# A change to a kernel

A Trainium2 kernel in raw Bass. Each change is traced through the code before it is run; then its result is given, and at the end why.

## The inputs

From the reference program:

~~~python
kernel_name = 'mk_gnn_resnorm_d1_gnn_r16_466f2a'
~~~

The reference program's inputs, by name, type and shape:

~~~text
x: float32 [3125, 128]
src: int32 [100000]
dst: int32 [100000]
edge_type_5: int32 [100000]
L0_gnn_W_Q: float32 [5, 8, 128, 16]
L0_gnn_W_K: float32 [5, 8, 128, 16]
L0_gnn_W_V: float32 [5, 8, 128, 16]
L0_gnn_attn_bias: float32 [5, 8]
L0_gnn_out_proj_w: float32 [128, 128]
L0_gnn_out_proj_b: float32 [128]
L0_gnn_ln_gamma: float32 [128]
L0_gnn_ln_beta: float32 [128]
~~~

## The kernel

This version passes the check below. Parts that the changes do not touch are left out, as marked.

~~~python
import concourse.bass as bass
from concourse import mybir
from contextlib import ExitStack
N = 3125
E = 100000
R = 5
H = 8
D = 16
C = 128
NB = 25
NQ = 196
HQ = 98
NT = 4 * NQ
KEYS = N * R
DUP_ROW = KEYS + 128
ROWS = 16128
QW = C + H
AW = C + H
NEG = -1.0e9
FAR = -1.0e30
EPS = 1e-5
SPAN = 24
SLOTS = 64
LC = H + 1
LAG = 22
KR = 26
OR = 24
PF = 3
SEEK = 500
# ... lines 30 to 33 left out
ALU = mybir.AluOpType
ACT = mybir.ActivationFunctionType
AX = mybir.AxisListType
def first_quad(b):
    return max(8 * b - 2, 0)
def last_quad(b):
    return min(8 * b + 9, NQ - 1)
def last_block(q):
    return min((16 * q + 58) // 128, NB - 1)
class Own:
    def __init__(self, sems, inc, per):
        self.sems = sems
        self.inc = inc
        self.per = per
    def wait(self, eng, turn):
        n = len(self.sems)
        if n == 1:
            eng.wait_ge(self.sems[0], (turn + 1) * (self.inc * self.per))
        else:
            eng.wait_ge(self.sems[turn % n], (turn // n + 1) * self.inc * self.per)
    def wait_all(self, eng, times):
        for t in range(max(times - len(self.sems), 0), times):
            self.wait(eng, t)
    def end(self, ins, i):
        sem = self.sems[0] if len(self.sems) == 1 else self.sems[i % len(self.sems)]
        for one in ins if isinstance(ins, list) else [ins]:
            one.then_inc(sem, self.inc)
class Counted:
    def __init__(self, sem, per):
        self.sem = sem
        self.per = per
        self.values = []
    def wait(self, eng, turn):
        eng.wait_ge(self.sem, self.values[turn])
    def wait_all(self, eng, times):
        self.wait(eng, times - 1)
    def end(self, ins, i):
        for one in ins if isinstance(ins, list) else [ins]:
            one.then_inc(self.sem, 1)
class Queues:
    def __init__(self, nc, ctx, parent=None):
        self.nc = nc
        self.ctx = ctx
        self.parent = parent
        self.steps = dict(parent.steps) if parent else {}
        names = ("scalar", "vector", "gpsimd", "tensor")
        self.tick = parent.tick if parent else ctx.enter_context(nc.semaphore("tick"))
        self.counts = parent.counts if parent else {k: ctx.enter_context(nc.semaphore("n_" + k)) for k in names}
        self.count = {}
        self.lists = {"sync": [], "scalar": [], "vector": [], "gpsimd": [], "tensor": []}
    def step(self, eng, name, inc, rolled):
        if name in self.steps:
            return
        inc, n, per = (*inc, 1)[:3] if isinstance(inc, tuple) else (inc, 1, 1)
        if inc == 1 and not rolled:
            self.steps[name] = Counted(self.counts[eng], per)
        else:
            self.steps[name] = Own([self.ctx.enter_context(self.nc.semaphore(f"s_{name}_{k}")) for k in range(n)],
                                   inc, per)
    def loop(self, count, body, rolled):
        for eng, name, inc, _, _ in body:
            self.step(eng, name, inc, rolled)
        for key in self.lists:
# ... lines 97 to 101 left out
            else:
                for i in range(count):
                    for _, name, inc, after, emit in mine:
                        fixed = [a if len(a) == 3 else (a[0], i + a[1]) for a in after]
                        self.lists[key].append((i, name, fixed, lambda e, i=i, emit=emit: emit(e, i)))
    def once(self, eng, name, inc, after, emit):
        self.step(eng, name, inc, False)
        self.lists[eng].append((-1, name, after, lambda e: emit(e, 0)))
    def at(self, eng, name, inc, turn, after, emit):
        self.step(eng, name, inc, False)
        self.lists[eng].append((turn, name, after, emit))
    def number(self):
        self.count = dict(self.parent.count) if self.parent else dict.fromkeys(self.lists, 0)
        for key, entries in self.lists.items():
            for turn, name, *_ in entries:
                if turn is not None and isinstance(self.steps[name], Counted):
                    one = self.steps[name]
                    self.count[key] += one.per
                    assert turn in (-1, len(one.values)), (name, turn, len(one.values))
                    one.values.append(self.count[key])
    def turn(self, eng, mine, i, key):
        for _, name, _, after, emit in mine:
            for a in after:
                if len(a) == 3:
                    self.steps[a[0]].wait_all(eng, a[2])
                elif a[1] == 0 or not isinstance(i, int) or i + a[1] >= 0:
                    self.steps[a[0]].wait(eng, i + a[1])
            if key == "gpsimd":
                eng.sem_inc(self.tick, 1)
            self.steps[name].end(emit(eng, i), i)
    def emit(self, key, eng):
        for entry in self.lists[key]:
            if entry[0] is None:
                _, mine, count = entry
                self.turn(eng, mine, 0, key)
                with eng.Fori(1, count) as i:
                    self.turn(eng, mine, i, key)
                continue
            turn, name, after, emit = entry
            for a in after:
                if len(a) == 3:
                    self.steps[a[0]].wait_all(eng, a[2])
                elif a[1] >= 0:
                    self.steps[a[0]].wait(eng, a[1])
            self.steps[name].end(emit(eng), max(turn, 0))
class Region:
    def __init__(self, ap):
        self.ap = ap
        self.off = 0
    def take(self, shape, dt=F32, parts=128):
        n = 1
        for k in shape:
            n *= k
        words = n if dt not in (BF16,) else (n + 1) // 2
        a = self.ap[0:parts, self.off:self.off + words]
        self.off += words
        if dt != F32:
            a = a.bitcast(dt)
        names = "abcde"[:len(shape)]
        if len(shape) > 1:
            a = a.rearrange(f"p ({' '.join(names)}) -> p {' '.join(names)}",
                            **{m: k for m, k in zip(names, shape)})
        return a
def build(nc, x, src, dst, typ, wq, wk, wv, bias, wo, bo, gamma, beta, out):
    ctx = ExitStack()
    with ctx:
        def sb(name, shape, dt=F32):
            return ctx.enter_context(nc.sbuf_tensor(name, shape, dt))
        def ps(name, shape, dt=F32):
            return ctx.enter_context(nc.psum_tensor(name, shape, dt))
        KV = nc.dram_tensor("KVtab", [NB * 640, 2 * C], F32).ap()
        QT = nc.dram_tensor("Qtab", [NB * 640, QW], F32).ap()
        MX = nc.dram_tensor("MXtab", [ROWS, H], F32).ap()
        ACC = nc.dram_tensor("ACCtab", [ROWS, AW], F32).ap()
        CT = nc.dram_tensor("Ctab", [NB * 640, 48], BF16).ap()
        LB = [nc.dram_tensor(f"Ltab{b}", [(last_quad(b) - first_quad(b) + 1) * 512, LC], F32).ap() for b in range(NB)]
        ring = sb("ring", [128, KR * 4 * 2 * C])
        pool = sb("pool", [128, 11776])
        xs = sb("xs", [128, NB, C])
        aggT = sb("aggT", [128, NB * 128 + 32])
        hb = sb("hb", [128, 5, C])
        keyf = sb("keyf", [128, NT])
        kvi = sb("kvi", [128, NT], U32)
        relk = sb("relk", [128, NT], BF16)
        reln = sb("reln", [128, NT], BF16)
        woT = sb("woT", [128, C])
        bb = sb("bb", [128, R, H])
        bob = sb("bob", [128, C])
        gab = sb("gab", [128, C])
        beb = sb("beb", [128, C])
        ident = sb("ident", [128, 128])
        identb = sb("identb", [128, 128], BF16)
        pid = sb("pid", [128, 1])
        nk = sb("nk", [128, R, NB])
        io32 = sb("io32", [128, 32], BF16)
        strel = sb("strel", [128, NB], U32)
        n0i = sb("n0i", [1, NQ], I32)
        kbi = sb("kbi", [1, NQ], I32)
        flag = sb("flag", [1, 1], I32)
        pp = [ps(f"pp{i}", [128, 512]) for i in range(8)]
        early = Region(pool[:, :])
        xT = early.take([NB * 128])
        W = early.take([3, R, C])
# ... lines 205 to 213 left out
        ft = temp.take([2, 512], F32, HQ)
        junk = natd.bitcast(F32)[:, :, 0:576]
        far5 = temp.take([2, 2], I32, 100)
        far5f = temp.take([2, 2], F32, 100)
        cmp1 = temp.take([NB, 200])
        woS = temp.take([C])
        tri = sb("tri", [128, 128])
        rows = temp.take([NB, SEEK], I32)
        rowsf = rows.bitcast(F32)
        nf = temp.take([NB])
        cnt = temp.take([NB])
        qi = temp.take([NB], U32)
        cnt2 = temp.take([NB])
        stf = temp.take([NB])
        n0f = temp.take([NQ])
        t4 = temp.take([NQ, 4])
        viol = temp.take([4], F32, HQ)
        v196 = temp.take([NQ])
        lim6 = temp.take([NQ])
        v25 = temp.take([2, NB])
        tot = temp.take([8])
        ones = temp.take([1])
        base = temp.take([NB])
        q = Queues(nc, ctx)
        once, loop = q.once, q.loop
        once("gpsimd", "id0", 1, [], lambda e, i: e.memset(ident[:, :], 0.0))
        once("gpsimd", "id", 1, [("id0", None, 1)], lambda e, i: e.affine_select(
            out=ident[:, :], in_=ident[:, :], compare_op=ALU.not_equal, fill=1.0, base=0,
            pattern=[[-1, 128]], channel_multiplier=1))
        once("gpsimd", "tri0", 1, [], lambda e, i: e.memset(tri[:, :], 1.0))
        once("gpsimd", "tri", 1, [("tri0", None, 1)], lambda e, i: e.affine_select(
            out=tri[:, :], in_=tri[:, :], compare_op=ALU.is_gt, fill=0.0, base=0,
            pattern=[[-1, 128]], channel_multiplier=1))
        once("gpsimd", "pid", 1, [], lambda e, i: e.iota(
            pid[:, :], [[0, 1]], base=0, channel_multiplier=1, allow_small_or_imprecise_dtypes=True))
        once("gpsimd", "nf", 1, [], lambda e, i: e.iota(
            nf[:, :], [[128, NB]], base=0, channel_multiplier=1, allow_small_or_imprecise_dtypes=True))
        once("gpsimd", "nk", 1, [], lambda e, i: e.iota(
            nk[:, :, :], [[1, R], [640, NB]], base=0, channel_multiplier=5, allow_small_or_imprecise_dtypes=True))
        once("gpsimd", "io32", 1, [], lambda e, i: e.iota(
            io32[:, :], [[1, 32]], base=0, channel_multiplier=0, allow_small_or_imprecise_dtypes=True))
        once("gpsimd", "base", 1, [], lambda e, i: e.iota(
            base[:, :], [[4096, NB]], base=0, channel_multiplier=0, allow_small_or_imprecise_dtypes=True))
        once("gpsimd", "ones", 1, [], lambda e, i: e.memset(ones[:, :], 1.0))
        edge = 0
        for b in range(NB):
            end = edge
            while end < NQ and last_block(end) == b:
                end += 1
            if end > edge:
                once("gpsimd", "lim6", 1, [], lambda e, i, a=edge, z=end, b=b: e.memset(
                    lim6[:, a:z], float(128 * (b + 1) - 26)))
            edge = end
        once("vector", "nz", 1, [], lambda e, i: e.memset(natd[:, :, :], N))
        once("vector", "nz", 1, [], lambda e, i: e.memset(nats[:, 1, :], 0))
        once("vector", "nz", 1, [], lambda e, i: e.memset(natt[:, 1, :], 0))
        once("vector", "xz", 1, [], lambda e, i: e.memset(xs[:, 24, :], 0.0))
        def window(c, n):
            v = dst[0:n * 512].rearrange("(r c) -> r c", c=512)
            return v
        once("sync", "nat", 16, [("nz", None, 3)], lambda e, i: e.dma_start(
            natd[0:98, 0, 0:512], dst[0:HQ * 512].rearrange("(r c) -> r c", c=512)))
# ... lines 276 to 295 left out
        NNAT = 14
# ... lines 297 to 344 left out
        def turned(m, c):
            return pp[2 * m + c][:, 0:4 * HQ].rearrange("p (j r) -> p r j", j=4)
        def place(t, c):
            return t[:, c * 4 * HQ:(c + 1) * 4 * HQ].rearrange("p (r j) -> p r j", j=4)
# ... lines 349 to 393 left out
        once("tensor", "wgo", 1, [("wl", None, 10), ("woT", None, 1)],
             lambda e, i: e.transpose(pp[7][:, 0:128], ident[:, :], ident[:, :]))
        def lift(e, b, out_, k, r0, r1):
            return e.matmul(out_, xT[:, b * 128:(b + 1) * 128],
                            W[:, k, r0:r1, :].rearrange("p r c -> p (r c)"), start=True, stop=True)
        def parts(ap):
            return ap.rearrange("p (r c) -> p r c", c=C)
# ... lines 401 to 462 left out
        def run(key, e):
            q.emit(key, e)
            q.steps["flag"].wait(e, 0)
            reg = e.alloc_register("way")
            e.reg_load(reg, flag[0:1, 0:1])
# ... lines 468 to 473 left out
            with e.Else():
                quick.emit(key, e)
                if key == "sync":
                    for name, n in quick.ends:
# ... lines 478 to 482 left out
        def _(e):
            run("sync", e)
        @block.scalar
        def _(e):
            run("scalar", e)
        @block.vector
        def _(e):
            run("vector", e)
        @block.gpsimd
        def _(e):
            run("gpsimd", e)
        @block.tensor
        def _(e):
            run("tensor", e)
def general(q, pp, v):
    once, loop = q.once, q.loop
    KV, QT, MX, ACC = v["KV"], v["QT"], v["MX"], v["ACC"]
    keyf, kvi, ident, tri, pid, aggT = (v[k] for k in ("keyf", "kvi", "ident", "tri", "pid", "aggT"))
    room = Region(v["ring"][:, :])
    def sb(name, shape, dt=F32):
        return room.take(shape[1:], dt)
    keyi = sb("g_keyi", [128, NT], U32)
    once("vector", "keyi", 1, [], lambda e, i: e.tensor_copy(keyi[:, :], keyf[:, :]))
    fillm = sb("fillm", [128, H])
    filla = sb("filla", [128, AW])
    kc = sb("g_kc", [128, 1])
    ki = sb("g_ki", [128, 1], U32)
    vi = sb("g_vi", [128, 1], U32)
    gkv = sb("g_kv", [128, 2 * C])
    gq = sb("g_q", [128, QW])
    gm = sb("g_m", [128, H])
    ga = sb("g_a", [128, AW])
    prod = sb("g_prod", [128, C])
    lg = sb("g_lg", [128, H])
    L = sb("g_L", [128, NT * H])
# ... lines 518 to 525 left out
    X = sb("g_X", [128, H, 128])
    mx = sb("g_mx", [128, H])
    ex = sb("g_ex", [128, H])
    EV = sb("g_EV", [128, AW])
    up = sb("g_up", [128, AW])
    KR, LB0, LB1, TT = pp[0][:, 0:128], pp[1], pp[2], pp[3][:, 0:AW]
    at = bass.ds
    def gather(buf, tab, idx):
        return lambda e, i: e.indirect_dma_start(buf[:, :], None, tab, bass.IndirectOffsetOnAxis(idx[:, 0:1], 0))
    def scatter(buf, tab, idx):
        return lambda e, i: e.indirect_dma_start(tab, bass.IndirectOffsetOnAxis(idx[:, 0:1], 0), buf[:, :], None)
    def row_of(col):
        return lambda e, i: e.matmul(KR, col[:, 0:1].broadcast_to([128, 128]), ident[:, :], start=True, stop=True)
    def spread(e, i):
        for h in range(H):
            last = e.matmul((LB0, LB1)[h // 4][:, (h % 4) * 128:(h % 4 + 1) * 128],
                            lg[:, h:h + 1].broadcast_to([128, 128]), ident[:, :], start=True, stop=True)
        return last
# ... lines 544 to 649 left out
def finish(q, pp, v):
    loop = q.loop
    xs, aggT, woT, bob, gab, beb, out = (v[k] for k in ("xs", "aggT", "woT", "bob", "gab", "beb", "out"))
    room = Region(v["pool"][:, :])
    res = room.take([NB, C])
    hb = room.take([2, C])
    st = room.take([2, 6])
    mv = room.take([2, 2])
    sd = room.take([2])
    epst = room.take([1])
    q.once("vector", "feps", 1, [], lambda e, i: e.memset(epst[:, :], EPS))
    def stats(p, src, before):
        return [
            ("vector", f"{p}bs", 1, before, lambda e, b: e.bn_stats(st[:, b % 2, :], src(b))),
            ("vector", f"{p}ba", 1, [(f"{p}bs", 0)], lambda e, b: e.bn_aggr(mv[:, b % 2, :], st[:, b % 2, :])),
            ("scalar", f"{p}sq", 1, [(f"{p}ba", 0), ("feps", None, 1)], lambda e, b: e.activation(
                sd[:, b % 2:b % 2 + 1], mv[:, b % 2, 1:2], ACT.Sqrt, bias=epst[:, 0:1])),
            ("vector", f"{p}rc", 1, [(f"{p}sq", 0)], lambda e, b: e.reciprocal(
                sd[:, b % 2:b % 2 + 1], sd[:, b % 2:b % 2 + 1])),
            ("vector", f"{p}nm", 1, [(f"{p}rc", 0)], lambda e, b: e.tensor_scalar(
                src(b), src(b), mv[:, b % 2, 0:1], sd[:, b % 2:b % 2 + 1], ALU.subtract, ALU.mult)),
        ]
# ... lines 672 to 688 left out
def fast(q, pp, v):
    q.ends = []
    at = q.at
    ring, xs, aggT, hb, keyf, kvi, relk, reln = (
        v[k] for k in ("ring", "xs", "aggT", "hb", "keyf", "kvi", "relk", "reln"))
    woT, bb, bob, gab, beb, identb, nk, io32, strel, n0i, kbi = (
        v[k] for k in ("woT", "bb", "bob", "gab", "beb", "identb", "nk", "io32", "strel", "n0i", "kbi"))
    pid, KV, QT, CT, LB, out = (v[k] for k in ("pid", "KV", "QT", "CT", "LB", "out"))
    kv = ring[:, :].rearrange("p (s j c) -> p s j c", s=KR, j=4)
    room = Region(v["pool"][:, :])
    ohr = room.take([OR, 4 * C], BF16)
    ohf = room.take([2, 4 * C])
    ab = room.take([2, 4 * C], BF16)
    X = room.take([R, H, SLOTS])
    prod = room.take([4 * C])
    av = room.take([2, 4 * C])
    assert room.off <= 11776
    sb = v["sb"]
    qwin = sb("qwin", [128, 3, C])
    cwin = sb("cwin", [128, 3, 48], BF16)
    ohn = sb("ohn", [128, 2, 4, 32])
    LR = sb("LR", [128, KR, 4, LC])
    lwin = sb("lwin", [128, 2, SLOTS * LC])
    pen = sb("pen", [128, R, SLOTS])
    mxs = sb("mxs", [128, R, H])
    m2 = sb("m2", [128, R, H])
    sm = sb("sm", [128, R, H])
    c16 = sb("c16", [128, R, 16])
    cres = sb("cres", [128, R, 16])
    cst = sb("cst", [128, 2, R, 3, 16], BF16)
    tt = sb("tt", [128, 2, 4, H])
    te = sb("te", [128, 2, 4, H])
    npid = sb("npid", [128, 1])
    one = sb("one", [128, 1])
    epst = sb("epst", [128, 1])
    st = sb("st", [128, 6])
    mv = sb("mv", [128, 2, 5, 2])
    sd = sb("sd", [128, 2, 5])
    PK = NB * 1
    at("vector", "npid", 1, 0, [("pid", None, 1)], lambda e: e.tensor_scalar(
        npid[:, :], pid[:, :], -1.0, None, ALU.mult))
    at("vector", "one", 1, 0, [], lambda e: e.memset(one[:, :], 1.0))
    at("vector", "eps", 1, 0, [], lambda e: e.memset(epst[:, :], EPS))
    at("vector", "az", 1, 0, [], lambda e: e.memset(aggT[:, :], 0.0))
    regs = {}
    def values(e, key, table, what, k):
        if k % 8 == 0 or (key, what) not in regs:
            base = k - k % 8
            n = min(8, NQ - base)
            if (key, what) not in regs:
                regs[key, what] = [e.alloc_register(f"{what}{m}") for m in range(8)]
            e.load(regs[key, what][:n], table[0:1, base:base + n])
        top = (N - 1) * (5 if table is kbi else 1)
        return e.snap(regs[key, what][k % 8], min_val=0, max_val=top)
    def gathers(k):
        def emit(e):
            return [e.indirect_dma_start(
                kv[:, k % KR, j, :], None, KV, bass.IndirectOffsetOnAxis(kvi[:, 4 * k + j:4 * k + j + 1], 0))
                for j in range(4)]
        at("gpsimd", "kv", (16, 6, 4), k, [("tabk", None, NB), ("kvi", None, 2), ("av", k - KR), ("prod", k - KR), ("kv", k - 6)]
           + ([("seekr", None, NB)] if k == 0 else []), emit)
    def spread(k):
        def emit(e):
            for j in range(4):
                last = e.matmul(pp[k % 2][:, j * C:(j + 1) * C],
                                relk[:, 4 * k + j:4 * k + j + 1].broadcast_to([128, 128]), identb[:, :],
                                start=True, stop=True)
            return last
        at("tensor", "bc", 1, k, [("relk", None, 1), ("pq0", None, NB), ("abs", k - 2)], emit)
        at("scalar", "abs", 1, k, [("bc", k), ("npid", 0), ("oh2", k - 2), ("tabq", None, NB)],
           lambda e: e.activation(ab[:, k % 2, :], pp[k % 2][:, :], ACT.Abs, bias=npid[:, 0:1]))
        at("scalar", "oh1", 1, k, [("abs", k), ("one", 0), ("qe", k - 2)],
           lambda e: e.activation(ohf[:, k % 2, :], ab[:, k % 2, :], ACT.Relu, bias=one[:, 0:1], scale=-1.0))
        at("scalar", "oh2", 1, k, [("abs", k), ("ce", k - OR)],
           lambda e: e.activation(ohr[:, k % OR, :], ab[:, k % 2, :], ACT.Relu, bias=one[:, 0:1], scale=-1.0))
    def load_q(k):
        at("sync", "qw", (16, 3), k, [("tabq", None, NB), ("kbi", None, 1), ("qe", k - 3)],
           lambda e: e.dma_start(qwin[:, k % 3, :], QT[bass.ds(values(e, "sync", kbi, "kq", k), 128), 0:C]))
    def queries(k):
        def emit(e):
            for j in range(4):
                last = e.matmul(pp[2 + k % 2][:, j * C:(j + 1) * C], ohf[:, k % 2, j * C:(j + 1) * C],
                                qwin[:, k % 3, :], start=True, stop=True)
            return last
        at("tensor", "qe", 1, k, [("oh1", k), ("qw", k), ("prod", k - 2)], emit)
    def holders(k):
        return [b for b in range(NB) if first_quad(b) <= k <= last_quad(b)]
    written = {}
    def logits(k):
        used = [(f"lb{b}", None, last_quad(b) - first_quad(b) + 1) for b in holders(k - KR)] if k >= KR else []
        at("vector", "prod", 1, k, [("qe", k), ("kv", k), ("red", k - 1)], lambda e: e.tensor_tensor(
            prod[:, :].rearrange("p (j c) -> p j c", j=4), pp[2 + k % 2][:, :].rearrange("p (j c) -> p j c", j=4),
            kv[:, k % KR, :, 0:C], ALU.mult))
        at("vector", "red", 1, k, [("prod", k), ("ta", k - KR)] + used, lambda e: e.tensor_reduce(
            LR[:, k % KR, :, 0:H], prod[:, :].rearrange("p (j h d) -> p j h d", j=4, d=D), AX.X, ALU.add))
        at("vector", "kc", 1, k, [("keyf", None, 2)], lambda e: e.tensor_copy(
            LR[:, k % KR, :, H], keyf[:, 4 * k:4 * k + 4]))
        for b in holders(k):
            t = written.get(b, 0)
            written[b] = t + 1
            f = (k - first_quad(b)) * 512
            at("sync", f"lb{b}", 16, t, [("red", k), ("kc", k)], lambda e, b=b, f=f: e.dma_start(
                LB[b][f:f + 512, :].rearrange("(p j) c -> p (j c)", j=4),
                LR[:, k % KR, :, :].rearrange("p j c -> p (j c)")))
    def fetch(b):
        n = last_quad(b) - first_quad(b) + 1
        at("gpsimd", "sg", (16, 2), b, [(f"lb{b}", None, n), ("xa4", b - 2), ("strel", None, 1)],
           lambda e: e.indirect_dma_start(lwin[:, b % 2, :], None, LB[b], bass.IndirectOffsetOnAxis(strel[:, b:b + 1], 0)))
    def maxima(b, rs):
        win = lwin[:, b % 2, :].rearrange("p (j c) -> p c j", c=LC)
        for r in rs:
            at("vector", f"pen{r}", 1, b, [("sg", b), (f"xa{r}", b - 1), ("nk", None, 1)], lambda e, r=r: e.tensor_scalar(
                pen[:, r, :], win[:, H, :], nk[:, r, b:b + 1], FAR, ALU.not_equal, ALU.mult))
            at("vector", f"xa{r}", 1, b, [(f"pen{r}", b), (f"ex{r}", b - 1)], lambda e, r=r: e.tensor_tensor(
                X[:, r, :, :], win[:, 0:H, :], pen[:, r, None, :].broadcast_to([128, H, SLOTS]), ALU.add))
            at("vector", f"xm{r}", 1, b, [(f"xa{r}", b), (f"ms{r}", b - 1)], lambda e, r=r: e.tensor_reduce(
                mxs[:, r, :], X[:, r, :, :], AX.X, ALU.max))
            at("vector", f"ms{r}", 1, b, [(f"xm{r}", b), (f"mt{r}", b - 1)], lambda e, r=r: e.tensor_tensor(
                m2[:, r, :], mxs[:, r, :], bb[:, r, :], ALU.add))
            at("vector", f"mt{r}", 1, b, [(f"ms{r}", b), (f"ex{r}", b - 1), ("cl1", b - 1)], lambda e, r=r: e.scalar_tensor_tensor(
                c16[:, r, 0:H], m2[:, r, :], NEG, bb[:, r, :], ALU.max, ALU.subtract))
            at("vector", f"mu{r}", 1, b, [(f"mt{r}", b)], lambda e, r=r: e.tensor_scalar(
                c16[:, r, 0:H], c16[:, r, 0:H], -1.0, None, ALU.mult))
    def exps(b, r):
        def emit(e):
            return [e.activation(X[:, r, h, :], X[:, r, h, :], ACT.Exp, bias=c16[:, r, h:h + 1],
                                 accum_out=sm[:, r, h:h + 1]) for h in range(H)]
        at("scalar", f"ex{r}", (1, 1, H), b, [(f"mu{r}", b), (f"xm{r}", b), ("ra", b - 1)], emit)
    def constants(b):
        at("vector", "ra", 1, b, [(f"ex{r}", b) for r in range(R)], lambda e: e.tensor_scalar(
            c16[:, :, H:16], sm[:, :, :], 1e-12, None, ALU.add))
        at("vector", "rb", 1, b, [("ra", b)], lambda e: e.reciprocal(c16[:, :, H:16], c16[:, :, H:16]))
        cs = cst[:, b % 2, :, :, :]
        at("vector", "ch", 1, b, [("rb", b), ("cw", b - 2)], lambda e: e.tensor_copy(cs[:, :, 0, :], c16[:, :, :]))
        at("vector", "cl0", 1, b, [("ch", b)], lambda e: e.tensor_tensor(
            cres[:, :, :], c16[:, :, :], cs[:, :, 0, :], ALU.subtract))
        at("vector", "cm", 1, b, [("cl0", b)], lambda e: e.tensor_copy(cs[:, :, 1, :], cres[:, :, :]))
        at("vector", "cl1", 1, b, [("cm", b)], lambda e: e.tensor_tensor(
            cs[:, :, 2, :], cres[:, :, :], cs[:, :, 1, :], ALU.subtract))
        at("sync", "cw", (16, 2), b, [("cl1", b)], lambda e: e.dma_start(
            CT[b * 640:(b + 1) * 640, :].rearrange("(p r) c -> p (r c)", r=R),
            cs.rearrange("p r m c -> p (r m c)")))
    def load_c(k):
        n = last_block(k) + 1
        at("sync", "cl", (16, 3), k, [("cw", None, n), ("kbi", None, 1), ("ce", k - 3)],
           lambda e: e.dma_start(cwin[:, k % 3, :], CT[bass.ds(values(e, "sync", kbi, "kc", k), 128), :]))
    def bring(k):
        def emit(e):
            for j in range(4):
                for m in range(3):
                    last = e.matmul(pp[4 + k % 2][:, j * 16:(j + 1) * 16], ohr[:, k % OR, j * C:(j + 1) * C],
                                    cwin[:, k % 3, m * 16:(m + 1) * 16], start=(m == 0), stop=(m == 2))
            return last
        at("tensor", "ce", 1, k, [("oh2", k), ("cl", k), ("atn", k - 2)], emit)
    def consts_of(k, lo):
        return pp[4 + k % 2][:, 0:64].rearrange("p (j c) -> p j c", j=4)[:, :, lo:lo + H]
    def shift(k):
        at("vector", "ta", 1, k, [("ce", k), ("te", k - 2), ("red", k)], lambda e: e.tensor_tensor(
            tt[:, k % 2, :, :], LR[:, k % KR, :, 0:H], consts_of(k, 0), ALU.add))
        at("scalar", "te", 1, k, [("ta", k), ("atn", k - 2)], lambda e: e.activation(
            te[:, k % 2, :, :], tt[:, k % 2, :, :], ACT.Exp))
    def weigh(k):
        at("vector", "on", 1, k, [("reln", None, 2), ("io32", None, 1), ("ag", k - 2)], lambda e: e.tensor_tensor(
            ohn[:, k % 2, :, :], reln[:, 4 * k:4 * k + 4, None].broadcast_to([128, 4, 32]),
            io32[:, None, :].broadcast_to([128, 4, 32]), ALU.is_equal))
        at("vector", "atn", 1, k, [("te", k), ("av", k - 2)], lambda e: e.tensor_tensor(
            te[:, k % 2, :, :], te[:, k % 2, :, :], consts_of(k, H), ALU.mult))
        at("vector", "av", 1, k, [("atn", k), ("ag", k - 2)], lambda e: e.tensor_tensor(
            av[:, k % 2, :].rearrange("p (j h d) -> p j h d", j=4, d=D),
            kv[:, k % KR, :, C:2 * C].rearrange("p j (h d) -> p j h d", d=D),
            te[:, k % 2, :, :, None].broadcast_to([128, 4, H, D]), ALU.mult))
        def emit(e):
            for j in range(4):
                last = e.matmul(pp[6 + k % 2][:, 0:32], av[:, k % 2, j * C:(j + 1) * C], ohn[:, k % 2, j, :],
                                start=(j == 0), stop=(j == 3))
            return last
        at("tensor", "ag", 1, k, [("av", k), ("on", k), ("aa", k - 2)]
           + [("h0", b) for b in range(NB) if last_quad(b) + 1 == k - 2], emit)
    def gather_in(k):
        def emit(e):
            to = aggT[:, bass.ds(values(e, "vector", n0i, "na", k), 32)]
            return e.tensor_tensor(to, to, pp[6 + k % 2][:, 0:32], ALU.add)
        at("vector", "aa", 1, k, [("ag", k), ("az", 0), ("aa", k - 1), ("n0i", None, 1)], emit)
    def project(b):
        P = pp[6 + (last_quad(b) + 1) % 2][:, 128:256]
        m = b % 5
        g = b // 5
        at("tensor", "fo", 1, b, [("aa", min(last_quad(b) + 1, NQ - 1)), ("woT", None, 1), ("h0", b - 1)], lambda e: e.matmul(
            P, aggT[:, b * 128:(b + 1) * 128], woT[:, :], start=True, stop=True))
        at("vector", "h0", 1, b, [("fo", b), ("n2", b - 5), ("od", g - 1)] if b >= 5 else [("fo", b)],
           lambda e: e.tensor_tensor(hb[:, m, :], P, bob[:, :], ALU.add))
        at("vector", "h1", 1, b, [("h0", b)], lambda e: e.tensor_tensor(
            hb[:, m, :], hb[:, m, :], xs[:, b, :], ALU.add))
        at("vector", "b1", 1, b, [("h1", b)], lambda e: e.bn_stats(st[:, :], hb[:, m, :]))
        at("vector", "b2", 1, b, [("b1", b)], lambda e: e.bn_aggr(mv[:, 0, m, :], st[:, :]))
    def norm1(g):
        at("scalar", "q1", 1, g, [("b2", 5 * g + 4), ("eps", 0)], lambda e: e.activation(
            sd[:, 0, :], mv[:, 0, :, 1], ACT.Sqrt, bias=epst[:, 0:1]))
        at("vector", "r1", 1, g, [("q1", g)], lambda e: e.reciprocal(sd[:, 0, :], sd[:, 0, :]))
        for m in range(5):
            b = 5 * g + m
            at("vector", "n1", 1, b, [("r1", g)], lambda e, m=m: e.tensor_scalar(
                hb[:, m, :], hb[:, m, :], mv[:, 0, m, 0:1], sd[:, 0, m:m + 1], ALU.subtract, ALU.mult))
            at("vector", "g1", 1, b, [("n1", b)], lambda e, m=m: e.tensor_tensor(
                hb[:, m, :], hb[:, m, :], gab[:, :], ALU.mult))
            at("vector", "g2", 1, b, [("g1", b)], lambda e, m=m: e.tensor_tensor(
                hb[:, m, :], hb[:, m, :], beb[:, :], ALU.add))
            at("vector", "g3", 1, b, [("g2", b)], lambda e, m=m, b=b: e.tensor_tensor(
                hb[:, m, :], hb[:, m, :], xs[:, b, :], ALU.add))
            at("vector", "b3", 1, b, [("g3", b), ("b4", b - 1)], lambda e, m=m: e.bn_stats(st[:, :], hb[:, m, :]))
            at("vector", "b4", 1, b, [("b3", b)], lambda e, m=m: e.bn_aggr(mv[:, 1, m, :], st[:, :]))
    def norm2(g):
        at("scalar", "q2", 1, g, [("b4", 5 * g + 4), ("eps", 0)], lambda e: e.activation(
            sd[:, 1, :], mv[:, 1, :, 1], ACT.Sqrt, bias=epst[:, 0:1]))
        at("vector", "r2", 1, g, [("q2", g)], lambda e: e.reciprocal(sd[:, 1, :], sd[:, 1, :]))
        for m in range(5):
            b = 5 * g + m
            at("vector", "n2", 1, b, [("r2", g)], lambda e, m=m: e.tensor_scalar(
                hb[:, m, :], hb[:, m, :], mv[:, 1, m, 0:1], sd[:, 1, m:m + 1], ALU.subtract, ALU.mult))
        if g < 4:
            at("sync", "od", 16, g, [("n2", 5 * g + 4)], lambda e: e.dma_start(
                out[640 * g:640 * (g + 1), :].rearrange("(b p) c -> p b c", p=128), hb[:, :, :]))
        else:
            at("sync", "od", 16, 4, [("n2", 24)], lambda e: e.dma_start(
                out[2560:3072, :].rearrange("(b p) c -> p b c", p=128), hb[:, 0:4, :]))
            at("sync", "od", 16, 5, [("n2", 24)], lambda e: e.dma_start(out[3072:N, :], hb[0:53, 4, :]))
    for k in range(PF):
        gathers(k)
        load_q(k)
    spread(0)
    spread(1)
    queries(0)
    blocks = {}
    for b in range(NB):
        blocks.setdefault(8 * b + 9, []).append(b)
    out_at = {}
    for b in range(NB):
        out_at.setdefault(last_quad(b) + LAG + 2, []).append(b)
    groups = {}
    for g in range(5):
        groups[max(k for k, bs in out_at.items() if 5 * g + 4 in bs)] = g
    S = NQ + LAG + 3
    for s in range(S):
        c = s - LAG
        if s + PF < NQ:
            gathers(s + PF)
        for b in blocks.get(s - 1, []):
            fetch(b)
        if s + PF < NQ:
            load_q(s + PF)
        if 0 <= c + 1 < NQ:
            load_c(c + 1)
        if 0 <= c < NQ:
            bring(c)
            shift(c)
        if s + 2 < NQ:
            spread(s + 2)
        if s + 1 < NQ:
            queries(s + 1)
        if s < NQ:
            logits(s)
        if 0 <= c < NQ:
            weigh(c)
        if 0 <= c - 1 < NQ:
            gather_in(c - 1)
        for b in blocks.get(s - 2, []):
            maxima(b, (0, 1))
        for b in blocks.get(s - 3, []):
            maxima(b, (2, 3))
        for b in blocks.get(s - 4, []):
            maxima(b, (4,))
        for r in range(R):
            for b in blocks.get(s - 3 - r, []):
                exps(b, r)
        for b in blocks.get(s - 8, []):
            constants(b)
        for b in out_at.get(s, []):
            project(b)
        if s in groups:
            norm1(groups[s])
            norm2(groups[s])
    q.ends = [(f"lb{b}", last_quad(b) - first_quad(b) + 1) for b in range(NB)] + [("cw", NB), ("od", 6)]
_INS = ["x", "src", "dst", "edge_type_5", "L0_gnn_W_Q", "L0_gnn_W_K", "L0_gnn_W_V", "L0_gnn_attn_bias",
        "L0_gnn_out_proj_w", "L0_gnn_out_proj_b", "L0_gnn_ln_gamma", "L0_gnn_ln_beta"]
def kernel(**inputs):
    import numpy as np
    import concourse.bacc as bacc
    from concourse.bass_utils import run_bass_kernel_spmd
    nc = bacc.Bacc("TRN2", target_bir_lowering=False, num_devices=1)
    arrays, args = {}, []
    for name in _INS:
        a = np.ascontiguousarray(inputs[name])
        arrays["in_" + name] = a
        args.append(nc.dram_tensor("in_" + name, a.shape, mybir.dt.from_np(a.dtype), kind="ExternalInput").ap())
    args.append(nc.dram_tensor("out_0", (N, C), F32, kind="ExternalOutput").ap())
    build(nc, *args)
    r = run_bass_kernel_spmd(nc, [arrays], core_ids=[0])
    return r.results[0]["out_0"]
~~~

## The check

Each version is built for the chip and then run in the instruction-level simulator with its race detector on. The run must end, and the outputs must be finite and agree with the reference within bounds. A version can fail by a data race, a semaphore race, a deadlock, NaN or inf, wrong values, a read of memory that it has not written, or a refusal by the build. The simulator fills memory that was never written with NaN and refuses most reads of bytes that still belong to an earlier tile.

## Change 1, to the kernel above

~~~diff
--- before.py
+++ after.py
@@ -217,7 +217,6 @@
         far5f = temp.take([2, 2], F32, 100)
         cmp1 = temp.take([NB, 200])
         woS = temp.take([C])
-        tri = sb("tri", [128, 128])
         rows = temp.take([NB, SEEK], I32)
         rowsf = rows.bitcast(F32)
         nf = temp.take([NB])
@@ -239,10 +238,6 @@
         once("gpsimd", "id0", 1, [], lambda e, i: e.memset(ident[:, :], 0.0))
         once("gpsimd", "id", 1, [("id0", None, 1)], lambda e, i: e.affine_select(
             out=ident[:, :], in_=ident[:, :], compare_op=ALU.not_equal, fill=1.0, base=0,
-            pattern=[[-1, 128]], channel_multiplier=1))
-        once("gpsimd", "tri0", 1, [], lambda e, i: e.memset(tri[:, :], 1.0))
-        once("gpsimd", "tri", 1, [("tri0", None, 1)], lambda e, i: e.affine_select(
-            out=tri[:, :], in_=tri[:, :], compare_op=ALU.is_gt, fill=0.0, base=0,
             pattern=[[-1, 128]], channel_multiplier=1))
         once("gpsimd", "pid", 1, [], lambda e, i: e.iota(
             pid[:, :], [[0, 1]], base=0, channel_multiplier=1, allow_small_or_imprecise_dtypes=True))
@@ -497,11 +492,16 @@
 def general(q, pp, v):
     once, loop = q.once, q.loop
     KV, QT, MX, ACC = v["KV"], v["QT"], v["MX"], v["ACC"]
-    keyf, kvi, ident, tri, pid, aggT = (v[k] for k in ("keyf", "kvi", "ident", "tri", "pid", "aggT"))
+    keyf, kvi, ident, pid, aggT = (v[k] for k in ("keyf", "kvi", "ident", "pid", "aggT"))
     room = Region(v["ring"][:, :])
     def sb(name, shape, dt=F32):
         return room.take(shape[1:], dt)
     keyi = sb("g_keyi", [128, NT], U32)
+    tri = sb("g_tri", [128, 128])
+    once("gpsimd", "tri0", 1, [("flag", None, 1)], lambda e, i: e.memset(tri[:, :], 1.0))
+    once("gpsimd", "tri", 1, [("tri0", None, 1)], lambda e, i: e.affine_select(
+        out=tri[:, :], in_=tri[:, :], compare_op=ALU.is_gt, fill=0.0, base=0,
+        pattern=[[-1, 128]], channel_multiplier=1))
     once("vector", "keyi", 1, [], lambda e, i: e.tensor_copy(keyi[:, :], keyf[:, :]))
     fillm = sb("fillm", [128, H])
     filla = sb("filla", [128, AW])
@@ -721,13 +721,15 @@
     npid = sb("npid", [128, 1])
     one = sb("one", [128, 1])
     epst = sb("epst", [128, 1])
-    st = sb("st", [128, 6])
+    st = sb("st", [128, 2, 6])
+    onesr = sb("onesr", [1, 128])
     mv = sb("mv", [128, 2, 5, 2])
     sd = sb("sd", [128, 2, 5])
     PK = NB * 1
     at("vector", "npid", 1, 0, [("pid", None, 1)], lambda e: e.tensor_scalar(
         npid[:, :], pid[:, :], -1.0, None, ALU.mult))
     at("vector", "one", 1, 0, [], lambda e: e.memset(one[:, :], 1.0))
+    at("vector", "onesr", 1, 0, [], lambda e: e.memset(onesr[:, :], 1.0))
     at("vector", "eps", 1, 0, [], lambda e: e.memset(epst[:, :], EPS))
     at("vector", "az", 1, 0, [], lambda e: e.memset(aggT[:, :], 0.0))
     regs = {}
@@ -774,40 +776,50 @@
     def holders(k):
         return [b for b in range(NB) if first_quad(b) <= k <= last_quad(b)]
     written = {}
-    def logits(k):
+    def logits(k, part):
         used = [(f"lb{b}", None, last_quad(b) - first_quad(b) + 1) for b in holders(k - KR)] if k >= KR else []
-        at("vector", "prod", 1, k, [("qe", k), ("kv", k), ("red", k - 1)], lambda e: e.tensor_tensor(
-            prod[:, :].rearrange("p (j c) -> p j c", j=4), pp[2 + k % 2][:, :].rearrange("p (j c) -> p j c", j=4),
-            kv[:, k % KR, :, 0:C], ALU.mult))
-        at("vector", "red", 1, k, [("prod", k), ("ta", k - KR)] + used, lambda e: e.tensor_reduce(
-            LR[:, k % KR, :, 0:H], prod[:, :].rearrange("p (j h d) -> p j h d", j=4, d=D), AX.X, ALU.add))
-        at("vector", "kc", 1, k, [("keyf", None, 2)], lambda e: e.tensor_copy(
-            LR[:, k % KR, :, H], keyf[:, 4 * k:4 * k + 4]))
-        for b in holders(k):
-            t = written.get(b, 0)
-            written[b] = t + 1
-            f = (k - first_quad(b)) * 512
-            at("sync", f"lb{b}", 16, t, [("red", k), ("kc", k)], lambda e, b=b, f=f: e.dma_start(
-                LB[b][f:f + 512, :].rearrange("(p j) c -> p (j c)", j=4),
-                LR[:, k % KR, :, :].rearrange("p j c -> p (j c)")))
+        if part == 0:
+            at("vector", "prod", 1, k, [("qe", k), ("kv", k), ("red", k - 1)], lambda e: e.tensor_tensor(
+                prod[:, :].rearrange("p (j c) -> p j c", j=4), pp[2 + k % 2][:, :].rearrange("p (j c) -> p j c", j=4),
+                kv[:, k % KR, :, 0:C], ALU.mult))
+        elif part == 1:
+            at("vector", "red", 1, k, [("prod", k), ("ta", k - KR)] + used, lambda e: e.tensor_reduce(
+                LR[:, k % KR, :, 0:H], prod[:, :].rearrange("p (j h d) -> p j h d", j=4, d=D), AX.X, ALU.add))
+        elif part == 2:
+            at("vector", "kc", 1, k, [("keyf", None, 2)] + used, lambda e: e.tensor_copy(
+                LR[:, k % KR, :, H], keyf[:, 4 * k:4 * k + 4]))
+        else:
+            for b in holders(k):
+                t = written.get(b, 0)
+                written[b] = t + 1
+                f = (k - first_quad(b)) * 512
+                at("sync", f"lb{b}", 16, t, [("red", k), ("kc", k)], lambda e, b=b, f=f: e.dma_start(
+                    LB[b][f:f + 512, :].rearrange("(p j) c -> p (j c)", j=4),
+                    LR[:, k % KR, :, :].rearrange("p j c -> p (j c)")))
     def fetch(b):
         n = last_quad(b) - first_quad(b) + 1
         at("gpsimd", "sg", (16, 2), b, [(f"lb{b}", None, n), ("xa4", b - 2), ("strel", None, 1)],
            lambda e: e.indirect_dma_start(lwin[:, b % 2, :], None, LB[b], bass.IndirectOffsetOnAxis(strel[:, b:b + 1], 0)))
-    def maxima(b, rs):
+    def maxima(b, r, part):
         win = lwin[:, b % 2, :].rearrange("p (j c) -> p c j", c=LC)
-        for r in rs:
-            at("vector", f"pen{r}", 1, b, [("sg", b), (f"xa{r}", b - 1), ("nk", None, 1)], lambda e, r=r: e.tensor_scalar(
+        if part == 0:
+            at("vector", f"pen{r}", 1, b, [("sg", b), (f"xa{r}", b - 1), ("nk", None, 1)], lambda e: e.tensor_scalar(
                 pen[:, r, :], win[:, H, :], nk[:, r, b:b + 1], FAR, ALU.not_equal, ALU.mult))
-            at("vector", f"xa{r}", 1, b, [(f"pen{r}", b), (f"ex{r}", b - 1)], lambda e, r=r: e.tensor_tensor(
+        elif part == 1:
+            at("vector", f"xa{r}", 1, b, [(f"pen{r}", b), (f"ex{r}", b - 1)], lambda e: e.tensor_tensor(
                 X[:, r, :, :], win[:, 0:H, :], pen[:, r, None, :].broadcast_to([128, H, SLOTS]), ALU.add))
-            at("vector", f"xm{r}", 1, b, [(f"xa{r}", b), (f"ms{r}", b - 1)], lambda e, r=r: e.tensor_reduce(
+        elif part == 2:
+            at("vector", f"xm{r}", 1, b, [(f"xa{r}", b), (f"ms{r}", b - 1)], lambda e: e.tensor_reduce(
                 mxs[:, r, :], X[:, r, :, :], AX.X, ALU.max))
-            at("vector", f"ms{r}", 1, b, [(f"xm{r}", b), (f"mt{r}", b - 1)], lambda e, r=r: e.tensor_tensor(
+        elif part == 3:
+            at("vector", f"ms{r}", 1, b, [(f"xm{r}", b), (f"mt{r}", b - 1)], lambda e: e.tensor_tensor(
                 m2[:, r, :], mxs[:, r, :], bb[:, r, :], ALU.add))
-            at("vector", f"mt{r}", 1, b, [(f"ms{r}", b), (f"ex{r}", b - 1), ("cl1", b - 1)], lambda e, r=r: e.scalar_tensor_tensor(
-                c16[:, r, 0:H], m2[:, r, :], NEG, bb[:, r, :], ALU.max, ALU.subtract))
-            at("vector", f"mu{r}", 1, b, [(f"mt{r}", b)], lambda e, r=r: e.tensor_scalar(
+        elif part == 4:
+            at("vector", f"mt{r}", 1, b, [(f"ms{r}", b), (f"ex{r}", b - 1), ("cl1", b - 1)],
+               lambda e: e.scalar_tensor_tensor(
+                   c16[:, r, 0:H], m2[:, r, :], NEG, bb[:, r, :], ALU.max, ALU.subtract))
+        else:
+            at("vector", f"mu{r}", 1, b, [(f"mt{r}", b)], lambda e: e.tensor_scalar(
                 c16[:, r, 0:H], c16[:, r, 0:H], -1.0, None, ALU.mult))
     def exps(b, r):
         def emit(e):
@@ -847,16 +859,20 @@
             tt[:, k % 2, :, :], LR[:, k % KR, :, 0:H], consts_of(k, 0), ALU.add))
         at("scalar", "te", 1, k, [("ta", k), ("atn", k - 2)], lambda e: e.activation(
             te[:, k % 2, :, :], tt[:, k % 2, :, :], ACT.Exp))
-    def weigh(k):
-        at("vector", "on", 1, k, [("reln", None, 2), ("io32", None, 1), ("ag", k - 2)], lambda e: e.tensor_tensor(
-            ohn[:, k % 2, :, :], reln[:, 4 * k:4 * k + 4, None].broadcast_to([128, 4, 32]),
-            io32[:, None, :].broadcast_to([128, 4, 32]), ALU.is_equal))
-        at("vector", "atn", 1, k, [("te", k), ("av", k - 2)], lambda e: e.tensor_tensor(
-            te[:, k % 2, :, :], te[:, k % 2, :, :], consts_of(k, H), ALU.mult))
-        at("vector", "av", 1, k, [("atn", k), ("ag", k - 2)], lambda e: e.tensor_tensor(
-            av[:, k % 2, :].rearrange("p (j h d) -> p j h d", j=4, d=D),
-            kv[:, k % KR, :, C:2 * C].rearrange("p j (h d) -> p j h d", d=D),
-            te[:, k % 2, :, :, None].broadcast_to([128, 4, H, D]), ALU.mult))
+    def weigh(k, part):
+        if part == 0:
+            at("vector", "on", 1, k, [("reln", None, 2), ("io32", None, 1), ("ag", k - 2)], lambda e: e.tensor_tensor(
+                ohn[:, k % 2, :, :], reln[:, 4 * k:4 * k + 4, None].broadcast_to([128, 4, 32]),
+                io32[:, None, :].broadcast_to([128, 4, 32]), ALU.is_equal))
+        elif part == 1:
+            at("vector", "atn", 1, k, [("te", k), ("av", k - 2)], lambda e: e.tensor_tensor(
+                te[:, k % 2, :, :], te[:, k % 2, :, :], consts_of(k, H), ALU.mult))
+        else:
+            at("vector", "av", 1, k, [("atn", k), ("ag", k - 2)], lambda e: e.tensor_tensor(
+                av[:, k % 2, :].rearrange("p (j h d) -> p j h d", j=4, d=D),
+                kv[:, k % KR, :, C:2 * C].rearrange("p j (h d) -> p j h d", d=D),
+                te[:, k % 2, :, :, None].broadcast_to([128, 4, H, D]), ALU.mult))
+    def collect(k):
         def emit(e):
             for j in range(4):
                 last = e.matmul(pp[6 + k % 2][:, 0:32], av[:, k % 2, j * C:(j + 1) * C], ohn[:, k % 2, j, :],
@@ -872,38 +888,39 @@
     def project(b):
         P = pp[6 + (last_quad(b) + 1) % 2][:, 128:256]
         m = b % 5
-        g = b // 5
-        at("tensor", "fo", 1, b, [("aa", min(last_quad(b) + 1, NQ - 1)), ("woT", None, 1), ("h0", b - 1)], lambda e: e.matmul(
-            P, aggT[:, b * 128:(b + 1) * 128], woT[:, :], start=True, stop=True))
-        at("vector", "h0", 1, b, [("fo", b), ("n2", b - 5), ("od", g - 1)] if b >= 5 else [("fo", b)],
-           lambda e: e.tensor_tensor(hb[:, m, :], P, bob[:, :], ALU.add))
-        at("vector", "h1", 1, b, [("h0", b)], lambda e: e.tensor_tensor(
-            hb[:, m, :], hb[:, m, :], xs[:, b, :], ALU.add))
-        at("vector", "b1", 1, b, [("h1", b)], lambda e: e.bn_stats(st[:, :], hb[:, m, :]))
-        at("vector", "b2", 1, b, [("b1", b)], lambda e: e.bn_aggr(mv[:, 0, m, :], st[:, :]))
-    def norm1(g):
-        at("scalar", "q1", 1, g, [("b2", 5 * g + 4), ("eps", 0)], lambda e: e.activation(
-            sd[:, 0, :], mv[:, 0, :, 1], ACT.Sqrt, bias=epst[:, 0:1]))
-        at("vector", "r1", 1, g, [("q1", g)], lambda e: e.reciprocal(sd[:, 0, :], sd[:, 0, :]))
+        def emit(e):
+            e.matmul(P, aggT[:, b * 128:(b + 1) * 128], woT[:, :], start=True, stop=False)
+            return e.matmul(P, onesr[0:1, :], bob[0:1, :], start=False, stop=True)
+        at("tensor", "fo", 1, b, [("aa", min(last_quad(b) + 1, NQ - 1)), ("woT", None, 1), ("h0", b - 1),
+                                  ("onesr", 0)], emit)
+        at("vector", "h0", 1, b, [("fo", b)] + ([("n2", b - 5), ("od", b // 5 - 1)] if b >= 5 else []),
+           lambda e: e.tensor_tensor(hb[:, m, :], P, xs[:, b, :], ALU.add))
+    def project_stats(b):
+        m = b % 5
+        at("vector", "b1", 1, b, [("h0", b)], lambda e: e.bn_stats(st[:, 0, :], hb[:, m, :]))
+        at("vector", "b2", 1, b, [("b1", b)], lambda e: e.bn_aggr(mv[:, 0, m, :], st[:, 0, :]))
+    def root(g, n):
+        at("scalar", f"q{n}", 1, g, [(f"b{2 * n}", 5 * g + 4), ("eps", 0)], lambda e: e.activation(
+            sd[:, n - 1, :], mv[:, n - 1, :, 1], ACT.Sqrt, bias=epst[:, 0:1]))
+        at("vector", f"r{n}", 1, g, [(f"q{n}", g)], lambda e: e.reciprocal(sd[:, n - 1, :], sd[:, n - 1, :]))
+    def norm1(b, part):
+        g, m = b // 5, b % 5
+        y = hb[:, m, :]
+        if part == 0:
+            at("vector", "n1", 1, b, [("r1", g)], lambda e: e.scalar_tensor_tensor(
+                y, y, mv[:, 0, m, 0:1], gab[:, :], ALU.subtract, ALU.mult))
+        elif part == 1:
+            at("vector", "g1", 1, b, [("n1", b)], lambda e: e.scalar_tensor_tensor(
+                y, y, sd[:, 0, m:m + 1], xs[:, b, :], ALU.mult, ALU.add))
+        elif part == 2:
+            at("vector", "g2", 1, b, [("g1", b)], lambda e: e.tensor_tensor(y, y, beb[:, :], ALU.add))
+        elif part == 3:
+            at("vector", "b3", 1, b, [("g2", b)], lambda e: e.bn_stats(st[:, 1, :], y))
+        else:
+            at("vector", "b4", 1, b, [("b3", b)], lambda e: e.bn_aggr(mv[:, 1, m, :], st[:, 1, :]))
+    def norm2(g):
         for m in range(5):
-            b = 5 * g + m
-            at("vector", "n1", 1, b, [("r1", g)], lambda e, m=m: e.tensor_scalar(
-                hb[:, m, :], hb[:, m, :], mv[:, 0, m, 0:1], sd[:, 0, m:m + 1], ALU.subtract, ALU.mult))
-            at("vector", "g1", 1, b, [("n1", b)], lambda e, m=m: e.tensor_tensor(
-                hb[:, m, :], hb[:, m, :], gab[:, :], ALU.mult))
-            at("vector", "g2", 1, b, [("g1", b)], lambda e, m=m: e.tensor_tensor(
-                hb[:, m, :], hb[:, m, :], beb[:, :], ALU.add))
-            at("vector", "g3", 1, b, [("g2", b)], lambda e, m=m, b=b: e.tensor_tensor(
-                hb[:, m, :], hb[:, m, :], xs[:, b, :], ALU.add))
-            at("vector", "b3", 1, b, [("g3", b), ("b4", b - 1)], lambda e, m=m: e.bn_stats(st[:, :], hb[:, m, :]))
-            at("vector", "b4", 1, b, [("b3", b)], lambda e, m=m: e.bn_aggr(mv[:, 1, m, :], st[:, :]))
-    def norm2(g):
-        at("scalar", "q2", 1, g, [("b4", 5 * g + 4), ("eps", 0)], lambda e: e.activation(
-            sd[:, 1, :], mv[:, 1, :, 1], ACT.Sqrt, bias=epst[:, 0:1]))
-        at("vector", "r2", 1, g, [("q2", g)], lambda e: e.reciprocal(sd[:, 1, :], sd[:, 1, :]))
-        for m in range(5):
-            b = 5 * g + m
-            at("vector", "n2", 1, b, [("r2", g)], lambda e, m=m: e.tensor_scalar(
+            at("vector", "n2", 1, 5 * g + m, [("r2", g)], lambda e, m=m: e.tensor_scalar(
                 hb[:, m, :], hb[:, m, :], mv[:, 1, m, 0:1], sd[:, 1, m:m + 1], ALU.subtract, ALU.mult))
         if g < 4:
             at("sync", "od", 16, g, [("n2", 5 * g + 4)], lambda e: e.dma_start(
@@ -918,22 +935,24 @@
     spread(0)
     spread(1)
     queries(0)
-    blocks = {}
-    for b in range(NB):
-        blocks.setdefault(8 * b + 9, []).append(b)
-    out_at = {}
-    for b in range(NB):
-        out_at.setdefault(last_quad(b) + LAG + 2, []).append(b)
-    groups = {}
-    for g in range(5):
-        groups[max(k for k, bs in out_at.items() if 5 * g + 4 in bs)] = g
-    S = NQ + LAG + 3
+    S = NQ + LAG + 10
+    ready = {8 * b + 9: b for b in range(NB)}
+    done = {max(last_quad(b) + LAG + 3, 8 * b + LAG + 12): b for b in range(NB)}
+    last = {s: b // 5 for s, b in done.items() if b % 5 == 4}
     for s in range(S):
         c = s - LAG
         if s + PF < NQ:
             gathers(s + PF)
-        for b in blocks.get(s - 1, []):
-            fetch(b)
+        if s - 1 in ready:
+            fetch(ready[s - 1])
+        stats = [(ready[s - 2 - r], r) for r in range(R) if s - 2 - r in ready]
+        norms = [(5 * last[s - 1 - m] + m) for m in range(5) if s - 1 - m in last]
+        def share(part):
+            for b, r in stats:
+                maxima(b, r, part)
+            for b in norms:
+                if part < 5:
+                    norm1(b, part)
         if s + PF < NQ:
             load_q(s + PF)
         if 0 <= c + 1 < NQ:
@@ -945,28 +964,42 @@
             spread(s + 2)
         if s + 1 < NQ:
             queries(s + 1)
+        if 0 <= c - 1 < NQ:
+            collect(c - 1)
+        if s - 8 in ready:
+            constants(ready[s - 8])
+        if s in last:
+            root(last[s], 1)
         if s < NQ:
-            logits(s)
+            logits(s, 0)
+        share(0)
         if 0 <= c < NQ:
-            weigh(c)
+            weigh(c, 0)
+        if s < NQ:
+            logits(s, 1)
+        share(1)
+        if 0 <= c < NQ:
+            weigh(c, 1)
+        if s < NQ:
+            logits(s, 2)
+            logits(s, 3)
+        share(2)
+        if 0 <= c < NQ:
+            weigh(c, 2)
+        share(3)
         if 0 <= c - 1 < NQ:
             gather_in(c - 1)
-        for b in blocks.get(s - 2, []):
-            maxima(b, (0, 1))
-        for b in blocks.get(s - 3, []):
-            maxima(b, (2, 3))
-        for b in blocks.get(s - 4, []):
-            maxima(b, (4,))
-        for r in range(R):
-            for b in blocks.get(s - 3 - r, []):
-                exps(b, r)
-        for b in blocks.get(s - 8, []):
-            constants(b)
-        for b in out_at.get(s, []):
-            project(b)
-        if s in groups:
-            norm1(groups[s])
-            norm2(groups[s])
+        share(4)
+        if s in done:
+            project(done[s])
+        share(5)
+        if s - 1 in done:
+            project_stats(done[s - 1])
+        for b, r in [(ready[s - 3 - r], r) for r in range(R) if s - 3 - r in ready]:
+            exps(b, r)
+        if s - 6 in last:
+            root(last[s - 6], 2)
+            norm2(last[s - 6])
     q.ends = [(f"lb{b}", last_quad(b) - first_quad(b) + 1) for b in range(NB)] + [("cw", NB), ("od", 6)]
 _INS = ["x", "src", "dst", "edge_type_5", "L0_gnn_W_Q", "L0_gnn_W_K", "L0_gnn_W_V", "L0_gnn_attn_bias",
         "L0_gnn_out_proj_w", "L0_gnn_out_proj_b", "L0_gnn_ln_gamma", "L0_gnn_ln_beta"]
~~~

### Trace

1. Hunks in order.
- `build`: `tri` leaves static SBUF (−512 B per partition); gpsimd steps `tri0` and `tri` are removed.
- `general`: `tri` is taken from `ring` and written by gpsimd after `flag`.
- `fast` buffers: `st` becomes [128, 2, 6]; new `onesr` [1, 128] with a vector memset.
- `logits`, `maxima`, `weigh`: split into parts; `kc` gains `used`; `ag` moves into `collect`.
- `project`: second matmul `onesr`×`bob` accumulates into `P` (pp[6]); `h1` is removed; `b1`/`b2` move to `project_stats`.
- `root`, `norm1`, `norm2`: regrouped; `g3` and the wait `("b4", b - 1)` are removed.
- Schedule: `S` = 228, new `ready`, `done`, `last`, new order inside a step.

2. Space. Printed `build` tensors: ring 106496, pool 47104, xs 12800, aggT 12928, hb 2560, keyf and kvi 6272, relk and reln 3136, woT/bb/bob/gab/beb/ident/identb 2976, the small ones 2240: 196512 B. `fast` tensors: qwin 1536, cwin 288, ohn 1024, LR 3744, lwin 4608, pen 1280, mxs/m2/sm 480, c16 and cres 640, cst 960, tt and te 512, three columns 12, st 48, onesr 512, mv 80, sd 40: 15764 B. Total 212276 B against about 208 KiB = 212992 B usable, as the Trainium skill gives in "SBUF — State Buffer". Net growth is +24 B, with a few hundred bytes spare before padding. The new steps are `Counted`, so no semaphore is added.

3. `tri` in `general`. `tri0` waits on `flag`, and `tri` waits on `tri0`, which orders the two gpsimd instructions. Its readers, the building of `v` and the branch in `run` are left out. `quick.emit` stands under `e.Else()`; the trace follows that path.

4. Schedule numbers. `ready` keys are 9, 17, …, 201. `done` keys: for b ≤ 23 both terms give 8b + 34, so 34, 42, …, 218; for b = 24, max(220, 226) = 226. `last` = {66: 0, 106: 1, 146: 2, 186: 3, 226: 4}. The assert in `number` needs ascending turns. `fo`, `h0`, `b1`, `b2` rise with b; `n1` for g = 0 comes at s = 67…71 as b = 0…4; each `pen{r}` comes once per block. Does any `Counted` wait name a turn never queued? `b2` 24 is queued at s = 227, `n2` is asked up to 19, `r1` up to 4. All exist, so the lookups succeed.

5. Softmax part, b = 0. `fetch` is at s = 10, `maxima(0, r)` at s = 11 + r, `exps(0, r)` at the end of s = 12 + r, `constants(0)` at s = 17. `ra` waits on `ex4`, queued at s = 16, a step earlier. `load_c(k)` runs at s = k + 21 and first needs block b at k = 8b − 3, s = 8b + 18. `cw` b is queued at 8b + 17, ahead of it on sync. For b = 24 this is 209 against 210. The `c16` overwrite of the next block keeps `("cl1", b - 1)` and `ex{r}`.

6. `logits` and `collect`. `kc` writes `LR[:, k % KR, :, H]`, last read by the `lb` DMAs of k − 26; `used` now covers them directly. `collect(k)` is queued at s = k + 23 and waits on `av` k and `on` k from s = k + 22. `on` k waits on `ag` k − 2, queued at k + 21. `aa` k follows `ag` k in the same step. Every wait points backwards in queue order.

7. `project(0)` at s = 34. `P` = pp[6][:, 128:256]. Is an `ag` group or an `aa` read live in pp[6]? `fo` waits on `aa` 10, the last reader of that bank, and `ag` 11 uses pp[7]. The next writer, `ag` 12 at s = 35, waits on `("h0", 0)` since last_quad(0) + 1 = 10 = k − 2. The first matmul has `start=True` and writes all 128 partitions × 128 columns, so the bits are set and the `start=False` matmul adds. Operands: `onesr[0:1, :]` is K = 1, M = 128; `bob[0:1, :]` is K = 1, N = 128; both fp32 in SBUF at partition 0. The page "PSUM — Partial Sum Buffer" warns of writes from different row tiles of one tiling mode into one bank; both matmuls here start at row 0. `onesr` is covered by `("onesr", 0)`. The load of `bob` is left out, and `fo` names no wait on it.

8. `st` and the arithmetic. `b1` waits on `h0` b, a vector count above that of `b2` b − 1, queued seven steps before. `b3` waits on `g2` b, a count above `b4` b − 1. The chain gives (y − mean)·gab, then ·rstd + xs, then + beb, equal to the old sum.

9. `root(last[s], 1)`, first trip s = 66, g = 0. The step queues in this order:
- `if s in last: root(last[s], 1)`: scalar `q1` 0 waits on `(f"b{2 * n}", 5 * g + 4)` = `("b2", 4)`; vector `r1` 0 waits on `("q1", 0)`.
- later in s = 66, `if s in done: project(done[s])` with done[66] = 4: `fo` 4 and vector `h0` 4.
- at s = 67, `if s - 1 in done: project_stats(done[s - 1])`: vector `b1` 4 and `b2` 4.

Does `b2` 4 come before `r1` 0 on vector? At s = 65 the key 64 is not in `done`; `b2` 3 was queued at s = 59. So the vector list holds `r1` 0, then `h0` 4, then `b1` 4 and `b2` 4. `emit` walks that list in order and issues `eng.wait_ge` before each entry; the same PSUM page states that the ScalarE and VectorE queues are strict FIFO. Vector halts at the wait for `q1` 0. Scalar halts at the wait for the `n_vector` count of `b2` 4, which exceeds the count of `r1` 0. Only vector instructions increment `n_vector`, and those needed lie behind the halted wait. The old code called `norm1` after `project(b)`, which held `b2`. The cycle r1 → q1 → b2 → r1 is closed on every schedule.

10. Tail. For g = 4, s = 226, and the loop ends at 227. Only `norm1(20, ·)` is queued; `root(4, 2)` and `norm2(4)` would need s = 232. `od` turns 4 and 5 are never issued, while `q.ends` holds `("od", 6)`: the `od` semaphore reaches 64 of 96. The consuming lines in `run` are cut, but this points to a second hang and unwritten rows 2560 to 3124, behind the first.

11. Weighing. The build should go through: turns ascend, lookups exist, and space grows by 24 B. Before s = 66 the new accesses are ordered by printed waits, apart from the tensor read of `bob`, whose writer is not printed; a race there is only possible. The cycle of step 9 is certain once the fast path runs and is met at s = 66, ahead of the truncated tail. The forecast is a deadlock between `r1` 0 on vector and `q1` 0 on scalar.

Verdict before the run: it deadlocks (chance of passing: 3 in 100).

### Result

The version deadlocked.

~~~text
DeadlockException: Deadlock detected!
simulate(): machine quiescent with 22 timeline(s) still parked — deadlock:
  Core 0: DVE waits for ACT, ACT waits for DVE.
  The program has branches, so an instruction said to be still to come may never run.
  Core 0: DVE is stuck at I-15193 (Reciprocal, kernel.py:905): n_scalar (Sem101) is 632 and must be >= 633. ACT I-7537 (Activation, kernel.py:903) would add 1, but comes 2 instructions after I-7536, where ACT is stuck; 1260 more instructions would add to it.
  Core 0: ACT is stuck at I-7536 (EventSemaphore, just before kernel.py:903): n_vector (Sem102) is 836 and must be >= 866. DVE I-15193 (Reciprocal, kernel.py:905) would add 1, but DVE is stuck at it; 1994 more instructions would add to it.
  Core 0: SP is stuck at I-1959 (EventSemaphore, just before kernel.py:796): n_vector (Sem102) is 836 and must be >= 840. DVE I-15193 (Reciprocal, kernel.py:905) would add 1, but DVE is stuck at it; 1994 more instructions would add to it.
  Core 0: PE is stuck at I-29707 (Matmult, kernel.py:772):
~~~

## Trying a fix

Step 9 found this cycle: DVE's `Reciprocal` at n_scalar 633 is `r1` 0, and ACT's wait for n_vector 866 is `q1` 0 waiting on `b2` 4, 29 counts past `r1` 0 (837). SP's 840 is `red` 66. The `PE` line is cut. Step 10's tail needs mending too.

~~~diff
--- before.py
+++ after.py
@@ -936,8 +936,8 @@
     spread(1)
     queries(0)
-    S = NQ + LAG + 10
+    S = NQ + LAG + 16
     ready = {8 * b + 9: b for b in range(NB)}
     done = {max(last_quad(b) + LAG + 3, 8 * b + LAG + 12): b for b in range(NB)}
-    last = {s: b // 5 for s, b in done.items() if b % 5 == 4}
+    last = {s + 1: b // 5 for s, b in done.items() if b % 5 == 4}
     for s in range(S):
         c = s - LAG
@@ -969,6 +969,4 @@
         if s - 8 in ready:
             constants(ready[s - 8])
-        if s in last:
-            root(last[s], 1)
         if s < NQ:
             logits(s, 0)
@@ -996,4 +994,6 @@
         if s - 1 in done:
             project_stats(done[s - 1])
+        if s in last:
+            root(last[s], 1)
         for b, r in [(ready[s - 3 - r], r) for r in range(R) if s - 3 - r in ready]:
             exps(b, r)
~~~

`r1` now follows `b2` in the same step, and `n1` starts one step later. For g = 0, `norm2` falls at s = 73, before `h0` 5 at s = 74, so that wait still points backwards. For g = 4 it falls at 233, the last step of S = 234, and all six `od` turns are issued. No space or semaphore is added. The remaining risk is the unprinted load of `bob`, or a hidden fault past s = 66; a pass is likely. Chance of passing: 87 in 100.

The patched version passed the check.

The pass confirms the order `b2`, `r1`, `n1` and the longer loop together; neither was tested alone, and the patched version was not run on a chip. The patch cures the cycle and keeps every part of the change. It moves `root(g, 1)` and what follows it one step later: for g = 0, `n1` now starts at s = 68 instead of 67, and `norm2` falls at s = 73 instead of 72. The move of `tri` lies in `general`, outside the fast path that the deadlock messages show, so the pass is no evidence for it.

## Why change 1 failed

The rule comes from the code: `emit` walks each engine's list in order and sets a `wait_ge` before each entry, so a wait on a count that only a later entry of the same list reaches is never met, even when the wait leads through another engine.

In the kernel before the change `project(b)` held `b2` and was queued before `norm1`, which held `q1` and `r1`.

A chip would hang as well (not run): the Trainium skill, "PSUM — Partial Sum Buffer", gives both queues as strict FIFO.

The trace in hindsight. Step 9 decided it and holds. Step 3 rested on the left-out branch in `run`; the stuck Reciprocal and Activation of `root` show that the fast path ran. The run started, which shows that the tensors counted in step 2 fit. Step 10's second hang rested on cut lines of `run` and was not run; the patched version lengthens `S` and lacks that fault. The tensor read of `bob` in step 7 rested on a left-out load; the patched version keeps those waits and drew no race report.

To carry over. When a change splits steps into parts and moves them to new offsets of a schedule loop, work out the loop step and list position of each wait's producer, also through another engine, and confirm that it is not queued behind the waiter on an in-order engine. Check too that the loop bound reaches the largest offset of the last group.
